# A change to a kernel

A Trainium2 kernel in raw Bass. Each change is traced through the code before it is run; then its result is given, and at the end why.

## The inputs

From the reference program:

~~~python
kernel_name = 'mk_pixart_resid_d1_seqx_r8_e7ac68'
~~~

The reference program's inputs, by name, type and shape:

~~~text
x: float32 [32, 128, 128]
ctx_1024: float32 [32, 128, 128]
condB_pt: float32 [32]
_lenS2: int32 [32]
L0_xcond_W_a: float32 [128, 128]
L0_xcond_W_c: float32 [128, 256]
L0_ffn_W_gate: float32 [128, 8]
L0_ffn_W_in: float32 [8, 128, 512]
L0_ffn_b_in: float32 [8, 512]
L0_ffn_W_out: float32 [8, 512, 128]
L0_ffn_b_out: float32 [8, 128]
~~~

## The kernel

This version passes the check below. Parts that the changes do not touch are left out, as marked.

~~~python
import numpy as np
import concourse.bass as bass
from concourse import mybir
from contextlib import ExitStack
F32 = mybir.dt.float32
F32R = mybir.dt.float32r
# ... lines 7 to 12 stand in the diff
P = 128
NB = 32
GB = 4
NG = NB // GB
NH = 2
HB = NB // NH
HG = NG // NH
E = 8
K = 2
M = 512
MC = M // P
ST = (HB * P * K + E * (P - 1)) // P
T = NH * ST
ROW = 132
# ... lines 27 to 29 left out
UN = 4
WCH = 1024
EPS = 1e-5
WINDOW = 16.0
DEV_POW = 128.0
# ... lines 35 to 41 stand in the diff
        def sem(name):
            return es.enter_context(nc.semaphore(name))
        bank = [es.enter_context(nc.psum_tensor(f"bank{i}", [P, 512], F32)) for i in range(8)]
# ... lines 45 to 56 stand in the diff
        tilei = sb("tilei", [P, ST])
        filler = sb("filler", [P, ROW])
        wa, wc = sb("wa", [P, P]), sb("wc", [P, 2 * P])
        waT, wcT = sb("waT", [P, P]), sb("wcT", [P, 2, P])
# ... lines 61 to 79 stand in the diff
        encT, Gs, Vs = sb("encT", [P, GB, P]), sb("Gs", [P, GB, P]), sb("Vs", [P, 2, GB, P])
        nmax, ssum, rinv = sb("nmax", [P, 2, GB]), sb("ssum", [P, 2, GB]), sb("rinv", [P, 2, GB])
        ex, al, alT = sb("ex", [P, GB, P]), sb("al", [P, GB, P]), sb("alT", [P, GB, P])
# ... lines 83 to 89 stand in the diff
        m1, m2, k1, k2 = (sb(n, [P, HB]) for n in ("m1", "m2", "k1", "k2"))
        md, me, mw = (sb(n, [P, HB]) for n in ("md", "me", "mw"))
        wt = sb("wt", [P, K, NB])
# ... lines 93 to 96 left out
        ecmp, eraw = sb("ecmp", [P, ST, E]), sb("eraw", [P, ST])
        eidf, eidi = sb("eidf", [P, T]), sb("eidi", [P, T], I32)
        xin = [sb(f"xin{i}", [P, ROW]) for i in range(UN)]
        xhi = [sb(f"xhi{i}", [P, P], F32R) for i in range(2)]
# ... lines 101 to 117 stand in the diff
        s_yb = [sem(f"s_yb{a}") for a in range(2)]
        s_out = sem("s_out")
        s_cst, s_id, s_fil2 = sem("s_cst"), sem("s_id"), sem("s_fil2")
# ... lines 121 to 142 stand in the diff
            v = r + d
# ... lines 144 to 164 stand in the diff
                sp.dma_start(xs[:, bass.ds(GB * g, GB), :],
                             x[bass.ds(GB * g, GB)].rearrange("b q h -> q b h")).then_inc(s_x[a], 16)
            def load_ctx(k, a):
# ... lines 168 to 192 stand in the diff
                wait(sp, t_dst, t - UN + 1)
                sp.dma_start(xin[a][:, :], slots[bass.ds(t * P, P), :]).then_inc(s_xin[a], 16)
            sp.wait_ge(s_scat[0], 16 * K * HB)
# ... lines 196 to 212 left out
            ev = eout.rearrange("(p n) d -> p n d", p=P)
# ... lines 214 to 222 left out
        @block.gpsimd
        def _(pool):
            g = nc.gpsimd
# ... lines 226 to 231 stand in the diff
            g.affine_select(out=ident[:, :], in_=ident[:, :], compare_op=ALU.not_equal, fill=1.0,
                            base=0, pattern=[[-1, P]], channel_multiplier=1).then_inc(s_id, 1)
            g.affine_select(out=tri[:, :], in_=tri[:, :], compare_op=ALU.is_gt, fill=0.0,
                            base=0, pattern=[[1, P]], channel_multiplier=-1).then_inc(s_id, 1)
            g.memset(neg[:, :], -1e9).then_inc(s_cst, 1)
            g.memset(ones_b[:, :], 1.0).then_inc(s_cst, 1)
            g.memset(ones8[:, :], 1.0).then_inc(s_cst, 1)
# ... lines 239 to 241 left out
            g.memset(filler[:, 0:P], 0.0).then_inc(s_fil2, 1)
            g.memset(filler[:, P:ROW], SKIP).then_inc(s_fil2, 1)
            g.iota(rows[:, :, TOKEN], [[K, NB]], base=0, channel_multiplier=K * NB,
                   allow_small_or_imprecise_dtypes=True).then_inc(s_cst, 1)
            g.memset(rows[:, :, SECOND + 1:ROW], 0.0).then_inc(s_cst, 1)
            def rstd(mv, ve, rs, a, s_mv, s_ve, s_rs, n):
                pool.wait_ge(s_mv, n)
# ... lines 249 to 303 stand in the diff
                    return
                t = UN * kk + a
                pool.wait_ge(t_y, t + 1)
                pool.wait_ge(t_dst, t + 1)
                wait(pool, s_idle, t)
# ... lines 309 to 417 stand in the diff
                    act.wait_ge(t_xT, t + 1)
                    wait(act, t_up, t - 1)
                    sc.activation(xhi[a % 2][:, :], p_xT[:, 0:P], ACT.Copy).then_inc(t_xhi, 1)
            act.wait_ge(t_xT, 1)
            sc.activation(xhi[0][:, :], p_xT[:, 0:P], ACT.Copy).then_inc(t_xhi, 1)
# ... lines 423 to 431 left out
        def _(dve):
# ... lines 433 to 436 left out
            v.tensor_scalar(w_lo[:, :], ptc[:, :], -WINDOW, 0.0, ALU.add, ALU.max).then_inc(s_w1, 1)
            v.tensor_scalar(dist[:, :], idx[:, :], ptc[:, :], None, ALU.subtract).then_inc(s_w1, 1)
            dve.wait_ge(s_w1, 3)
            v.tensor_scalar(w_hi[:, :], ptc[:, :], WINDOW, lenf[:, :], ALU.add, ALU.min).then_inc(s_w2, 1)
            v.tensor_tensor(dist2[:, :], dist[:, :], dist[:, :], ALU.mult).then_inc(s_w3, 1)
            v.tensor_scalar(below[:, :], idx[:, :], w_lo[:, :], None, ALU.is_lt).then_inc(s_w2, 1)
# ... lines 443 to 455 stand in the diff
            def normalise(dstf, src, mv, rs, a, s_rs, s_done, n):
                dve.wait_ge(s_rs, n)
                for b in range(GB):
                    ins = v.tensor_scalar(dstf(b), src(b), mv[:, a, b, 0:1], rs[:, a, b:b + 1], ALU.subtract, ALU.mult)
                ins.then_inc(s_done, 1)
            def xsrc(g):
                return lambda b: xs[:, bass.ds(GB * g + b, 1), :].squeeze(1) if not isinstance(g, int) else xs[:, GB * g + b, :]
            def stats1(kk, a):
# ... lines 464 to 519 stand in the diff
                step(k, 0)
                step(k, 1)
            links = [0]
            def link(ins):
                links[0] += 1
                ins.then_inc(s_r, 1)
                dve.wait_ge(s_r, links[0])
            def wide(ap):
# ... lines 528 to 534 stand in the diff
                def first_of(src, m, k, oh):
                    link(v.tensor_reduce(m[:, :], src, AX, ALU.max))
                    link(v.tensor_tensor(r1[:, :, :], src, wide(m[:, :]), ALU.is_equal))
                    link(v.tensor_tensor(r2[:, :, :], r1[:, :, :], rev, ALU.mult))
# ... lines 539 to 546 left out
            def place(h):
# ... lines 548 to 572 left out
                v.tensor_tensor(wt[:, 1, n], me[:, :], wt[:, 0, n], ALU.mult).then_inc(s_route, 1)
# ... lines 574 to 576 left out
            step(3, 1)
            step(4, 0)
            step(4, 1)
# ... lines 580 to 608 stand in the diff
            def lo_x(t, a):
# ... lines 610 to 615 stand in the diff
                g = 2 * k + a
                dve.wait_ge(s_yb[a], 16 * (k + 1))
                for j in range(K):
                    if j:
                        dve.wait_ge(s_f1, g + 1)
                    for b in range(GB):
                        xa = xs[:, bass.ds(GB * g + b, 1), :].squeeze(1)
                        ins = v.scalar_tensor_tensor(xa, yb[:, a, K * b + j, :], wt[:, j, bass.ds(GB * g + b, 1)], xa,
# ... lines 624 to 629 left out
        def _(pe):
            mm, tr = nc.tensor.matmul, nc.tensor.transpose
# ... lines 632 to 637 left out
            def transpose4(dst_p, src, s):
                for b in range(GB):
# ... lines 640 to 698 stand in the diff
                    ins.then_inc(q["gate"], 1)
            def rank(h):
                pe.wait_ge(s_cnt, h + 1)
                pe.wait_ge(q["logc"], (HG + 1, NG)[h])
# ... lines 703 to 706 left out
                for n in range(HB):
                    ins = mm(p_cnt, ones_b[:, :], cnt[:, n, :], start=n == 0, stop=n == HB - 1)
# ... lines 709 to 716 left out
            step(3, 1)
            step(4, 0)
            step(4, 1)
# ... lines 720 to 743 stand in the diff
                kk, a, ok = live(k, r, 1, T, UN)
                if ok:
                    x_transpose(UN * kk + a, kk, a)
# ... lines 747 to 767 stand in the diff
    import numpy as _np
    import concourse.bacc as _bacc
    from concourse import mybir as _mybir
    from concourse.bass_utils import run_bass_kernel_spmd as _run
    ins = dict(x=x, ctx=ctx_1024, pt=condB_pt, lens=_lenS2, w_a=L0_xcond_W_a, w_c=L0_xcond_W_c, w_gate=L0_ffn_W_gate,
               w_in=L0_ffn_W_in, b_in=L0_ffn_b_in, w_out=L0_ffn_W_out, b_out=L0_ffn_b_out)
# ... lines 774 to 783 left out
~~~

## The check

Each version is built for the chip and then run in the instruction-level simulator with its race detector on. The run must end, and the outputs must be finite and agree with the reference within bounds. A version can fail by a data race, a semaphore race, a deadlock, NaN or inf, wrong values, a read of memory that it has not written, or a refusal by the build. The simulator fills memory that was never written with NaN and refuses most reads of bytes that still belong to an earlier tile.

## Change 1, to the kernel above

~~~diff
--- before.py
+++ after.py
@@ -7,6 +7,7 @@
 BF16 = mybir.dt.bfloat16
 I32 = mybir.dt.int32
 U32 = mybir.dt.uint32
+U8 = mybir.dt.uint8
 ALU = mybir.AluOpType
 ACT = mybir.ActivationFunctionType
 AX = mybir.AxisListType.X
@@ -35,7 +36,8 @@
 def build(nc, x, ctx_in, pt, lens, w_a, w_c, w_gate, w_in, b_in, w_out, b_out, out):
     slots = nc.dram_tensor("slots", [T * P, ROW], F32, kind="Internal").ap()
     eout = nc.dram_tensor("eout", [NROWS, P], F32, kind="Internal").ap()
-    win_d = nc.dram_tensor("win_d", [NB, 2 * P], F32, kind="Internal").ap()
+    mask_d = nc.dram_tensor("mask_d", [NB, P], U8, kind="Internal").ap()
+    gauss_d = nc.dram_tensor("gauss_d", [NB, P], F32, kind="Internal").ap()
     with ExitStack() as es:
         def sb(name, shape, dt=F32):
             return es.enter_context(nc.sbuf_tensor(name, shape, dt))
@@ -45,12 +47,12 @@
         p_encT = p_G = bank[0]
         p_xnT, p_V, p_log, p_S, p_alT, p_O, p_xmT = bank[1], bank[2], bank[3], bank[4], bank[5], bank[6], bank[7]
         p_rank, p_cnt = bank[3][:, 128:256], bank[3][:, 256:256 + E]
-        p_H, p_hT, p_xT, p_Y = [bank[0], bank[1]], [bank[4], bank[5]], bank[7], bank[6]
+        p_H, p_hT, p_xT, p_Y = [bank[0], bank[1]], [bank[4], bank[5]], bank[7], [bank[6], bank[2]]
         ident = sb("ident", [P, P])
         tri = sb("tri", [P, P], BF16)
         ones_b = sb("ones_b", [P, P], BF16)
         neg = sb("neg", [P, 512])
-        mhalf, epsc = sb("mhalf", [P, GB]), sb("epsc", [P, GB])
+        mhalf, epsc, mone = sb("mhalf", [P, GB]), sb("epsc", [P, GB]), sb("mone", [P, GB])
         revidx = sb("revidx", [P, E])
         caps = sb("caps", [P, 16])
         ones8 = sb("ones8", [P, E])
@@ -61,19 +63,20 @@
         wg = sb("wg", [P, E])
         wraw = sb("wraw", [P, 2, WCH])
         wi_hi, wi_lo = sb("wi_hi", [P, E * M], F32R), sb("wi_lo", [P, E * M], F32R)
-        wo_hi, wo_lo = sb("wo_hi", [P, E * M], F32R), sb("wo_lo", [P, E * M], F32R)
+        wo = sb("wo", [P, E * M])
         binb, boutb = sb("binb", [P, E * M]), sb("boutb", [P, E * P])
         ptc, lenc, lenf = sb("ptc", [NB, 1]), sb("lenc", [NB, 1], I32), sb("lenf", [NB, 1])
         idx = sb("idx", [NB, P])
         w_lo, w_hi = sb("w_lo", [NB, 1]), sb("w_hi", [NB, 1])
         below, dist, dist2 = sb("below", [NB, P]), sb("dist", [NB, P]), sb("dist2", [NB, P])
         above = sb("above", [NB, P])
-        winall = sb("winall", [NB, 2 * P])
+        mask, gauss = sb("mask", [NB, P], U8), sb("gauss", [NB, P])
         xs = sb("xs", [P, NB, P])
         enc = sb("enc", [P, 2, GB, P])
-        win = sb("win", [P, 2, GB, 2, P])
+        mk, gs = sb("mk", [P, 2, GB, P], U8), sb("gs", [P, 2, GB, P])
         st1, mv1 = sb("st1", [P, 2, GB, 6]), sb("mv1", [P, 2, GB, 2])
         ve1, rs1 = sb("ve1", [P, 2, GB]), sb("rs1", [P, 2, GB])
+        mr1, nb1 = sb("mr1", [P, 2, GB]), sb("nb1", [P, 2, GB])
         st2, mv2 = sb("st2", [P, 2, GB, 6]), sb("mv2", [P, 2, GB, 2])
         ve2, rs2 = sb("ve2", [P, 2, GB]), sb("rs2", [P, 2, GB])
         xn, xnT = sb("xn", [P, 2, GB, P]), sb("xnT", [P, 2, GB, P])
@@ -83,7 +86,7 @@
         xm, xmT = sb("xm", [P, 2, GB, P]), sb("xmT", [P, GB, P])
         rows = sb("rows", [P, NB, ROW])
         logits = sb("logits", [P, NB, E])
-        idle_v, idle_p = sb("idle_v", [1, 1]), sb("idle_p", [1, 1])
+        idle_v, idle_p = sb("idle_v", [1, 4]), sb("idle_p", [1, 1])
         r1, r2, r3 = (sb(n, [P, HB, E]) for n in ("r1", "r2", "r3"))
         oh1, oh2 = sb("oh1", [P, HB, E]), sb("oh2", [P, HB, E])
         cnt = sb("cnt", [P, HB, E], BF16)
@@ -101,17 +104,17 @@
         xlo = [sb(f"xlo{i}", [P, P], F32R) for i in range(2)]
         pre = [sb(f"pre{i}", [P, M]) for i in range(2)]
         hid = [sb(f"hid{i}", [P, M]) for i in range(2)]
-        hhi = [sb(f"hhi{i}", [P, M], F32R) for i in range(2)]
-        hlo = [sb(f"hlo{i}", [P, M], F32R) for i in range(2)]
+        hT = [sb(f"hT{i}", [P, M]) for i in range(2)]
         ys = [sb(f"ys{i}", [P, P]) for i in range(UN)]
         dst = [sb(f"dst{i}", [P, 1], U32) for i in range(UN)]
         yb = wraw[:, :, :].rearrange("p a (n d) -> p a n d", d=P)
-        s_par, s_wt, s_win, s_wst = sem("s_par"), sem("s_wt"), sem("s_win"), sem("s_wst")
+        s_par, s_win, s_wst, s_wo = sem("s_par"), sem("s_win"), sem("s_wst"), sem("s_wo")
         s_x = [sem(f"s_x{a}") for a in range(2)]
         s_enc = [sem(f"s_enc{a}") for a in range(2)]
         s_winb = [sem(f"s_winb{a}") for a in range(2)]
         s_wraw = [sem(f"s_wraw{a}") for a in range(2)]
-        s_bias, s_fill = sem("s_bias"), sem("s_fill")
+        s_bias = sem("s_bias")
+        s_fill = [sem(f"s_fill{h}") for h in range(NH)]
         s_scat = [sem(f"s_scat{h}") for h in range(NH)]
         s_xin = [sem(f"s_xin{a}") for a in range(UN)]
         s_yst = [sem(f"s_yst{a}") for a in range(UN)]
@@ -121,22 +124,22 @@
         s_w1, s_w2, s_w3, s_g = sem("s_w1"), sem("s_w2"), sem("s_w3"), sem("s_g")
         s_wT, s_wTc = sem("s_wT"), sem("s_wTc")
         s_whi, s_wlo = sem("s_whi"), sem("s_wlo")
-        names = ("st1 mv1 ve1 rs1 xn st2 mv2 ve2 rs2 xm row Tenc encc Txn xnc G Gc V Vc S msk nmx exp rinv al "
+        names = ("st1 mv1 ve1 rs1 mr1 nb1 xn st2 mv2 ve2 rs2 xm row Tenc encc Txn xnc G Gc V Vc S msk nmx exp rinv al "
                  "Tal alc O tanh x1 Txm xmc gate logc").split()
         q = {n: sem("q_" + n) for n in names}
         s_sec, s_cnt, s_rank = sem("s_sec"), sem("s_cnt"), sem("s_rank")
         s_r, s_ra, s_rp, s_route = sem("s_r"), sem("s_ra"), sem("s_rp"), sem("s_route")
         t_xT, t_xhi, t_xlo, t_up, t_pre, t_gelu = (sem("t_" + n) for n in "xT xhi xlo up pre gelu".split())
-        t_hT, t_hhi, t_hlo, t_down, t_y, t_dst = (sem("t_" + n) for n in "hT hhi hlo down y dst".split())
-        s_idle = sem("s_idle")
+        t_hT, t_hc, t_down, t_y, t_dst = (sem("t_" + n) for n in "hT hc down y dst".split())
+        s_idle, s_rows = sem("s_idle"), sem("s_rows")
         s_f1, s_f2 = sem("s_f1"), sem("s_f2")
         block = es.enter_context(nc.Block())
         def wait(eng, s, value):
             if not (isinstance(value, int) and value <= 0):
                 eng.wait_ge(s, value)
-        def apart(eng):
+        def apart(eng, cell=0):
             if eng is nc.vector:
-                nc.vector.memset(idle_v[:, :], 0.0)
+                nc.vector.memset(idle_v[:, cell:cell + 1], 0.0)
             else:
                 nc.gpsimd.tensor_tensor(idle_p[:, :], mhalf[0:1, 0:1], mhalf[0:1, 0:1], ALU.add).then_inc(s_idle, 1)
         def live(k, r, d, n, u):
@@ -144,21 +147,18 @@
             kk, rr = k + v // u, v % u
             return kk, rr, (not isinstance(kk, int)) or 0 <= kk * u + rr < n
         def tile_loop(eng, step):
-            for r in range(UN):
-                step(0, r)
-            with eng.Fori(1, (T - 2) // UN) as k:
-                for r in range(UN):
-                    step(k, r)
-            for u in range((T - 2) // UN * UN, T + 3):
+            turns = (T - 2 * UN) // UN
+            for u in range(2 * UN - 1):
+                step(u // UN, u % UN)
+            with eng.Fori(1, 1 + turns) as k:
+                for r in range(UN - 1, 2 * UN - 1):
+                    step(k + r // UN, r % UN)
+            for u in range(2 * UN - 1 + turns * UN, T + 3):
                 step(u // UN, u % UN)
         @block.sync
         def _(sp):
             sp.dma_start(ptc[:, :], pt.rearrange("(b o) -> b o", o=1)).then_inc(s_win, 16)
             sp.dma_start(lenc[:, :], lens.rearrange("(b o) -> b o", o=1)).then_inc(s_win, 16)
-            sp.dma_start(xs[:, 0:GB, :], x[0:GB].rearrange("b q h -> q b h")).then_inc(s_x[0], 16)
-            sp.dma_start(wa[:, :], w_a).then_inc(s_par, 16)
-            sp.dma_start(wc[:, :], w_c).then_inc(s_par, 16)
-            sp.dma_start(wg[:, :], w_gate).then_inc(s_par, 16)
             def load_x(k, a):
                 g = 2 * k + a
                 wait(sp, s_x[a], 16 * k)
@@ -168,25 +168,57 @@
                 g = 2 * k + a
                 wait(sp, q["Tenc"], g - 1)
                 sp.dma_start(enc[:, a], ctx_in[bass.ds(GB * g, GB)].rearrange("b l h -> l b h")).then_inc(s_enc[a], 16)
+            def load_window(k, a):
+                g = 2 * k + a
                 wait(sp, q["al"], g - 1)
-                sp.dma_start(win[:, a].rearrange("p b t l -> p (b t l)"),
-                             win_d[bass.ds(GB * g, GB), :].rearrange("b l -> (b l)").partition_broadcast(P)
+                sp.dma_start(mk[:, a].rearrange("p b l -> p (b l)"),
+                             mask_d[bass.ds(GB * g, GB), :].rearrange("b l -> (b l)").partition_broadcast(P)
                              ).then_inc(s_winb[a], 16)
+                sp.dma_start(gs[:, a].rearrange("p b l -> p (b l)"),
+                             gauss_d[bass.ds(GB * g, GB), :].rearrange("b l -> (b l)").partition_broadcast(P)
+                             ).then_inc(s_winb[a], 16)
+            def copy_rows(k, a):
+                g = 2 * k + a
+                sp.wait_ge(q["xm"], g + 1)
+                sp.dma_start(rows[:, bass.ds(GB * g, GB), 0:P], xm[:, a]).then_inc(s_rows, 16)
+                sp.wait_ge(s_rows, 16 * (g + 1))
+            load_x(0, 0)
+            load_ctx(0, 0)
+            sp.dma_start(wa[:, :], w_a).then_inc(s_par, 16)
+            sp.dma_start(wc[:, :], w_c).then_inc(s_par, 16)
+            sp.dma_start(wg[:, :], w_gate).then_inc(s_par, 16)
             load_x(0, 1)
             sp.wait_ge(s_g, 2)
-            sp.dma_start(win_d, winall[:, :]).then_inc(s_wst, 16)
-            sp.wait_ge(s_wst, 16)
-            load_ctx(0, 0)
+            sp.dma_start(mask_d, mask[:, :]).then_inc(s_wst, 16)
+            sp.dma_start(gauss_d, gauss[:, :]).then_inc(s_wst, 16)
+            sp.wait_ge(s_wst, 32)
+            load_window(0, 0)
+            load_ctx(0, 1)
             load_x(1, 0)
-            load_ctx(0, 1)
-            with sp.Fori(1, NG // 2 - 1) as k:
-                load_x(k, 1)
-                load_ctx(k, 0)
-                load_x(k + 1, 0)
-                load_ctx(k, 1)
-            load_x(NG // 2 - 1, 1)
-            load_ctx(NG // 2 - 1, 0)
-            load_ctx(NG // 2 - 1, 1)
+            load_window(0, 1)
+            load_x(1, 1)
+            load_ctx(1, 0)
+            load_x(2, 0)
+            load_window(1, 0)
+            def step(k, r):
+                kk, a, ok = live(k, r, 1, NG, 2)
+                if ok:
+                    load_ctx(kk, a)
+                kk, a, ok = live(k, r, 3, NG, 2)
+                if ok:
+                    load_x(kk, a)
+                kk, a, ok = live(k, r, 1, NG, 2)
+                if ok:
+                    load_window(kk, a)
+                kk, a, ok = live(k, r, -2, NG, 2)
+                if ok:
+                    copy_rows(kk, a)
+            step(1, 0)
+            with sp.Fori(1, 2) as k:
+                step(k, 1)
+                step(k + 1, 0)
+            for st in range(5, NG + 2):
+                step(st // 2, st % 2)
             def load_tile(k, a):
                 t = UN * k + a
                 wait(sp, t_xT, t - UN + 1)
@@ -226,6 +258,7 @@
             g.iota(idx[:, :], [[1, P]], base=0, channel_multiplier=0, allow_small_or_imprecise_dtypes=True).then_inc(s_cst, 1)
             g.memset(mhalf[:, :], -0.5).then_inc(s_cst, 1)
             g.memset(epsc[:, :], EPS).then_inc(s_cst, 1)
+            g.memset(mone[:, :], -1.0).then_inc(s_cst, 1)
             g.memset(ident[:, :], 0.0).then_inc(s_id, 1)
             g.memset(tri[:, :], 1.0).then_inc(s_id, 1)
             pool.wait_ge(s_id, 2)
@@ -249,55 +282,52 @@
                 g.tensor_tensor(ve[:, a], mv[:, a, :, 1], epsc[:, :], ALU.add).then_inc(s_ve, 1)
                 pool.wait_ge(s_ve, n)
                 g.tensor_tensor(rs[:, a], ve[:, a], mhalf[:, :], ALU.pow).then_inc(s_rs, 1)
+            def rstd1(kk, a):
+                n = 2 * kk + a + 1
+                rstd(mv1, ve1, rs1, a, q["mv1"], q["ve1"], q["rs1"], n)
+                pool.wait_ge(q["rs1"], n)
+                g.tensor_tensor(mr1[:, a], mv1[:, a, :, 0], rs1[:, a], ALU.mult).then_inc(q["mr1"], 1)
+                pool.wait_ge(q["mr1"], n)
+                g.tensor_tensor(nb1[:, a], mr1[:, a], mone[:, :], ALU.mult).then_inc(q["nb1"], 1)
             def step(k, r):
-                s = 2 * k + r
                 kk, a, ok = live(k, r, -2, NG, 2)
                 if ok:
-                    gg = 2 * kk + a
-                    rstd(mv2, ve2, rs2, a, q["mv2"], q["ve2"], q["rs2"], gg + 1)
-                kk, a, ok = live(k, r, 1, NG, 2)
-                if ok:
-                    rstd(mv1, ve1, rs1, a, q["mv1"], q["ve1"], q["rs1"], 2 * kk + a + 1)
-                kk, a, ok = live(k, r, -2, NG, 2)
-                if ok:
-                    gg = 2 * kk + a
-                    pool.wait_ge(q["xm"], gg + 1)
-                    g.tensor_copy(rows[:, bass.ds(GB * gg, GB), 0:P], xm[:, a]).then_inc(q["row"], 1)
-            def split(i):
-                a, hi, lo = i % 2, wi_hi, wi_lo
-                if i >= E * M // WCH:
-                    hi, lo = wo_hi, wo_lo
-                c = i % (E * M // WCH) * WCH
-                pool.wait_ge(s_wraw[a], 16 * (i // 2 + 1))
-                g.tensor_copy(hi[:, c:c + WCH], wraw[:, a, :]).then_inc(s_whi, 1)
+                    rstd(mv2, ve2, rs2, a, q["mv2"], q["ve2"], q["rs2"], 2 * kk + a + 1)
+                kk, a, ok = live(k, r, 2, NG, 2)
+                if ok:
+                    rstd1(kk, a)
+            def split(k, a):
+                i = 2 * k + a
+                pool.wait_ge(s_wraw[a], 16 * (k + 1))
+                hi = wi_hi[:, bass.ds(i * WCH, WCH)]
+                g.tensor_copy(hi, wraw[:, a, :]).then_inc(s_whi, 1)
                 pool.wait_ge(s_whi, i + 1)
-                g.tensor_tensor(lo[:, c:c + WCH], wraw[:, a, :], hi[:, c:c + WCH].bitcast(F32), ALU.subtract).then_inc(s_wlo, 1)
+                g.tensor_tensor(wi_lo[:, bass.ds(i * WCH, WCH)], wraw[:, a, :], hi.bitcast(F32), ALU.subtract).then_inc(s_wlo, 1)
             def scatter(h, n0, n1):
                 for n in range(n0, n1):
                     for j in range(K):
                         g.indirect_dma_start(slots, bass.IndirectOffsetOnAxis(ap=slot[:, j, n:n + 1], axis=0),
                                              rows[:, n, :], None).then_inc(s_scat[h], 16)
-            rstd(mv1, ve1, rs1, 0, q["mv1"], q["ve1"], q["rs1"], 1)
+            rstd1(0, 0)
+            rstd1(0, 1)
             step(0, 0)
             step(0, 1)
-            for i in range(2 * E * M // WCH // 2):
-                split(i)
             with pool.Fori(1, 3) as k:
                 step(k, 0)
+                split(k - 1, 0)
                 step(k, 1)
+                split(k - 1, 1)
             step(3, 0)
-            pool.wait_ge(s_fill, 32)
+            pool.wait_ge(s_fill[0], 16)
             pool.wait_ge(s_route, 1)
-            pool.wait_ge(q["row"], HG)
+            pool.wait_ge(s_rows, 16 * HG)
             for i, (k, r) in enumerate(((3, 1), (4, 0), (4, 1))):
-                scatter(0, 3 * i, 3 * i + 3)
+                scatter(0, 2 * i, 2 * i + 2)
                 step(k, r)
-            scatter(0, 9, HB)
-            for i in range(2 * E * M // WCH // 2, 2 * E * M // WCH):
-                split(i)
+            scatter(0, 6, HB)
+            pool.wait_ge(s_fill[1], 16)
             pool.wait_ge(s_route, 2)
-            pool.wait_ge(q["row"], NG)
-            scatter(1, HB, NB)
+            pool.wait_ge(s_rows, 16 * NG)
             def store_y(k, r):
                 kk, a, ok = live(k, r, -3, T, UN)
                 if not ok:
@@ -309,109 +339,110 @@
                 apart(nc.gpsimd)
                 g.indirect_dma_start(eout, bass.IndirectOffsetOnAxis(ap=dst[a][:, :], axis=0), ys[a][:, :], None,
                                      bounds_check=NROWS - 1, oob_is_err=False).then_inc(s_yst[a], 16)
-            tile_loop(pool, store_y)
+            for i in range(HB):
+                scatter(1, HB + i, HB + i + 1)
+                for t in (2 * i, 2 * i + 1):
+                    store_y((t + 3) // UN, (t + 3) % UN)
+            t0 = 2 * HB
+            turns = (T - t0) // UN
+            with pool.Fori(t0 // UN, t0 // UN + turns) as k:
+                for r in range(UN):
+                    store_y(k + (r + 3) // UN, (r + 3) % UN)
+            for t in range(t0 + turns * UN, T):
+                store_y((t + 3) // UN, (t + 3) % UN)
         @block.scalar
         def _(act):
             sc = nc.scalar
             def load_w(i):
-                a = i % 2
+                a, n = i % 2, WCH // M
                 if i >= 2:
                     act.wait_ge(s_wlo, i - 1)
-                    act.wait_ge(s_wraw[a], 16 * (i // 2))
-                dst_w = wraw[:, a, :]
-                n = WCH // M
-                e0 = i % (E // n) * n
-                if i < E // n:
-                    act.dma_start(dst_w.rearrange("p (e m) -> p e m", e=n),
-                                  w_in[e0:e0 + n].rearrange("e d m -> d e m")).then_inc(s_wraw[a], 16)
-                else:
-                    act.dma_start(dst_w.rearrange("p (ec d) -> p ec d", d=P),
-                                  w_out[e0:e0 + n].rearrange("e (c m) d -> m (e c) d", m=P)).then_inc(s_wraw[a], 16)
-            load_w(0)
-            load_w(1)
+                act.dma_start(wraw[:, a, :].rearrange("p (e m) -> p e m", e=n),
+                              w_in[i * n:(i + 1) * n].rearrange("e d m -> d e m")).then_inc(s_wraw[a], 16)
+            def fill(h):
+                act.dma_start(slots.rearrange("(h p j) d -> h p j d", h=NH, p=P)[h],
+                              filler[:, :].unsqueeze(1).to_broadcast([P, ST, ROW])).then_inc(s_fill[h], 16)
             act.wait_ge(s_w3, 1)
-            sc.activation(winall[:, P:2 * P], dist2[:, :], ACT.Exp, scale=-1.0 / DEV_POW).then_inc(s_g, 1)
-            act.wait_ge(s_fil2, 2)
-            sl = slots.rearrange("(p j) d -> p j d", p=P)
-            for h in range(2):
-                act.dma_start(sl[:, ST * h:ST * (h + 1), :],
-                              filler[:, :].unsqueeze(1).to_broadcast([P, ST, ROW])).then_inc(s_fill, 16)
-            act.dma_start(binb[:, :], b_in.rearrange("e m -> (e m)").partition_broadcast(P)).then_inc(s_bias, 16)
-            act.dma_start(boutb[:, :], b_out.rearrange("e m -> (e m)").partition_broadcast(P)).then_inc(s_bias, 16)
+            sc.activation(gauss[:, :], dist2[:, :], ACT.Exp, scale=-1.0 / DEV_POW).then_inc(s_g, 1)
             act.wait_ge(s_wT, 3)
             for c in range(3):
                 sc.activation(waT[:, :] if c == 0 else wcT[:, c - 1, :], bank[1][:, c * P:(c + 1) * P],
                               ACT.Copy).then_inc(s_wTc, 1)
-            def evac(dst_ap, src, s_in, s_done, n, s_free=None, v=0):
+            def evac(dst_ap, src, s_in, s_done, n):
                 act.wait_ge(s_in, n)
-                if s_free is not None:
-                    wait(act, s_free, v)
                 sc.activation(dst_ap, src.rearrange("p (b c) -> p b c", b=GB), ACT.Copy).then_inc(s_done, 1)
+            def norm1(kk, a):
+                g = 2 * kk + a
+                act.wait_ge(q["nb1"], g + 1)
+                for b in range(GB):
+                    ins = sc.activation(xn[:, a, b, :], xs[:, bass.ds(GB * g + b, 1), :].squeeze(1), ACT.Identity,
+                                        scale=rs1[:, a, b:b + 1], bias=nb1[:, a, b:b + 1])
+                ins.then_inc(q["xn"], 1)
             def step(k, r):
-                kk, a, ok = live(k, r, -2, NG, 2)
-                if ok:
-                    gg = 2 * kk + a
-                    act.wait_ge(q["O"], gg + 1)
+                k0, a0, ok0 = live(k, r, 0, NG, 2)
+                k1, a1, ok1 = live(k, r, -1, NG, 2)
+                k2, a2, ok2 = live(k, r, -2, NG, 2)
+                kn, an, okn = live(k, r, 1, NG, 2)
+                g0, g1, g2 = 2 * k0 + a0, 2 * k1 + a1, 2 * k2 + a2
+                if ok0:
+                    evac(encT[:, :, :], p_encT[:, :], q["Tenc"], q["encc"], g0 + 1)
+                    evac(xnT[:, a0], p_xnT[:, :], q["Txn"], q["xnc"], g0 + 1)
+                    evac(Gs[:, :, :], p_G[:, :], q["G"], q["Gc"], g0 + 1)
+                    evac(Vs[:, a0], p_V[:, :], q["V"], q["Vc"], g0 + 1)
+                if ok1:
+                    evac(alT[:, :, :], p_alT[:, :], q["Tal"], q["alc"], g1 + 1)
+                if okn:
+                    norm1(kn, an)
+                if ok1:
+                    act.wait_ge(q["O"], g1 + 1)
                     sc.activation(p_O[:, :], p_O[:, :], ACT.Tanh).then_inc(q["tanh"], 1)
-                kk, a, ok = live(k, r, 0, NG, 2)
-                if ok:
-                    gg = 2 * kk + a
-                    evac(encT[:, :, :], p_encT[:, :], q["Tenc"], q["encc"], gg + 1, q["V"], gg)
-                kk, a, ok = live(k, r, -1, NG, 2)
-                if ok:
-                    gg = 2 * kk + a
-                    act.wait_ge(q["nmx"], gg + 1)
-                    wait(act, q["al"], gg)
+                if ok2:
+                    evac(xmT[:, :, :], p_xmT[:, :], q["Txm"], q["xmc"], g2 + 1)
+                if ok0:
+                    act.wait_ge(q["nmx"], g0 + 1)
                     for b in range(GB):
-                        ins = sc.activation(ex[:, b, :], p_S[:, b * P:(b + 1) * P], ACT.Exp, bias=nmax[:, a, b:b + 1],
-                                            accum_out=ssum[:, a, b:b + 1])
+                        ins = sc.activation(ex[:, b, :], p_S[:, b * P:(b + 1) * P], ACT.Exp, bias=nmax[:, a0, b:b + 1],
+                                            accum_out=ssum[:, a0, b:b + 1])
                     ins.then_inc(q["exp"], 1)
-                kk, a, ok = live(k, r, 0, NG, 2)
-                if ok:
-                    gg = 2 * kk + a
-                    evac(xnT[:, a], p_xnT[:, :], q["Txn"], q["xnc"], gg + 1, q["O"], gg - 1)
-                    evac(Gs[:, :, :], p_G[:, :], q["G"], q["Gc"], gg + 1, q["S"], gg)
-                    evac(Vs[:, a], p_V[:, :], q["V"], q["Vc"], gg + 1, q["O"], gg - 1)
-                kk, a, ok = live(k, r, -1, NG, 2)
-                if ok:
-                    gg = 2 * kk + a
-                    evac(alT[:, :, :], p_alT[:, :], q["Tal"], q["alc"], gg + 1, q["O"], gg)
-                kk, a, ok = live(k, r, -2, NG, 2)
-                if ok:
-                    gg = 2 * kk + a
-                    evac(xmT[:, :, :], p_xmT[:, :], q["Txm"], q["xmc"], gg + 1, q["gate"], gg)
-                    act.wait_ge(q["gate"], gg + 1)
-                    sc.activation(logits[:, bass.ds(GB * gg, GB), :],
+                if ok2:
+                    act.wait_ge(q["gate"], g2 + 1)
+                    sc.activation(logits[:, bass.ds(GB * g2, GB), :],
                                   p_log[:, 0:GB * E].rearrange("p (b e) -> p b e", b=GB), ACT.Copy).then_inc(q["logc"], 1)
-            pieces = 2 * E * M // WCH
+            def gate_exp(h):
+                act.wait_ge(s_ra, h + 1)
+                sc.activation(me[:, :], md[:, :], ACT.Exp).then_inc(s_rp, 1)
+            norm1(0, 0)
             step(0, 0)
+            act.wait_ge(s_fil2, 2)
+            load_w(0)
+            load_w(1)
+            fill(0)
             step(0, 1)
-            for i in range(2, pieces // 2):
-                load_w(i)
+            act.dma_start(wo[:, :].rearrange("p (ec d) -> p ec d", d=P),
+                          w_out.rearrange("e (c m) d -> m (e c) d", m=P)).then_inc(s_wo, 16)
             with act.Fori(1, 3) as k:
                 step(k, 0)
                 step(k, 1)
-            def gate_exp(h):
-                act.wait_ge(s_ra, h + 1)
-                sc.activation(me[:, :], md[:, :], ACT.Exp).then_inc(s_rp, 1)
-            for k in (3, 4):
-                step(k, 0)
-                if k == 3:
-                    gate_exp(0)
-                step(k, 1)
+            load_w(2)
+            load_w(3)
+            fill(1)
+            act.dma_start(binb[:, :], b_in.rearrange("e m -> (e m)").partition_broadcast(P)).then_inc(s_bias, 16)
+            act.dma_start(boutb[:, :], b_out.rearrange("e m -> (e m)").partition_broadcast(P)).then_inc(s_bias, 16)
+            step(3, 0)
+            gate_exp(0)
+            step(3, 1)
+            step(4, 0)
+            step(4, 1)
             gate_exp(1)
-            for i in range(pieces // 2, pieces):
-                load_w(i)
             def tile_step(k, r):
                 kk, a, ok = live(k, r, -1, T, UN)
                 if ok:
                     t = UN * kk + a
                     act.wait_ge(t_pre, t + 1)
-                    wait(act, t_hT, t - 1)
                     sc.activation(hid[a % 2][:, :], pre[a % 2][:, :], ACT.Gelu).then_inc(t_gelu, 1)
                     act.wait_ge(t_hT, t + 1)
                     wait(act, t_down, t - 1)
-                    sc.activation(hhi[a % 2][:, :], p_hT[a % 2][:, :], ACT.Copy).then_inc(t_hhi, 1)
+                    sc.activation(hT[a % 2][:, :], p_hT[a % 2][:, :], ACT.Copy).then_inc(t_hc, 1)
                 kk, a, ok = live(k, r, 1, T, UN)
                 if ok:
                     t = UN * kk + a
@@ -443,13 +474,13 @@
             dve.wait_ge(s_w2, 2)
             v.tensor_scalar(above[:, :], idx[:, :], w_hi[:, :], None, ALU.is_gt).then_inc(s_w2, 1)
             dve.wait_ge(s_w2, 3)
-            v.tensor_tensor(winall[:, 0:P], above[:, :], below[:, :], ALU.max).then_inc(s_g, 1)
+            v.tensor_tensor(mask[:, :], above[:, :], below[:, :], ALU.max).then_inc(s_g, 1)
             def stats(src, st, mv, a, s_st, s_mv, n):
                 for b in range(GB):
                     ins = v.bn_stats(st[:, a, b, :], src(b))
                 ins.then_inc(s_st, 1)
                 dve.wait_ge(s_st, n)
-                apart(nc.vector)
+                apart(nc.vector, 2 if st is st1 else 3)
                 for b in range(GB):
                     ins = v.bn_aggr(mv[:, a, b, :], st[:, a, b, :])
                 ins.then_inc(s_mv, 1)
@@ -464,56 +495,41 @@
                 g = 2 * kk + a
                 dve.wait_ge(s_x[a], 16 * (kk + 1))
                 stats(xsrc(g), st1, mv1, a, q["st1"], q["mv1"], g + 1)
-            def norm1(kk, a):
-                g = 2 * kk + a
-                wait(dve, q["Txn"], g - 1)
-                normalise(lambda b: xn[:, a, b, :], xsrc(g), mv1, rs1, a, q["rs1"], q["xn"], g + 1)
             def step(k, r):
-                kk, a, ok = live(k, r, -1, NG, 2)
-                if ok:
-                    g = 2 * kk + a
-                    dve.wait_ge(q["S"], g + 1)
-                    dve.wait_ge(s_winb[a], 16 * (kk + 1))
-                    apart(nc.vector)
-                    sv = p_S[:, :].rearrange("p (b l) -> p b l", b=GB)
-                    v.copy_predicated(sv, win[:, a, :, 0, :].bitcast(I32), neg[:, :].rearrange("p (b l) -> p b l", b=GB)
-                                      ).then_inc(q["msk"], 1)
-                    dve.wait_ge(q["msk"], g + 1)
-                    v.tensor_reduce(nmax[:, a, :], sv, AX, ALU.max, negate=True).then_inc(q["nmx"], 1)
-                kk, a, ok = live(k, r, -2, NG, 2)
-                if ok:
-                    g = 2 * kk + a
-                    dve.wait_ge(q["tanh"], g + 1)
-                    v.tensor_tensor(xs[:, bass.ds(GB * g, GB), :], p_O[:, :].rearrange("p (b h) -> p b h", b=GB),
-                                    xs[:, bass.ds(GB * g, GB), :], ALU.add).then_inc(q["x1"], 1)
-                    dve.wait_ge(q["x1"], g + 1)
-                    apart(nc.vector)
-                    stats(xsrc(g), st2, mv2, a, q["st2"], q["mv2"], g + 1)
-                kk, a, ok = live(k, r, -1, NG, 2)
-                if ok:
-                    g = 2 * kk + a
-                    dve.wait_ge(q["exp"], g + 1)
-                    v.reciprocal(rinv[:, a, :], ssum[:, a, :]).then_inc(q["rinv"], 1)
-                    dve.wait_ge(q["rinv"], g + 1)
-                    wait(dve, q["Tal"], g)
+                k0, a0, ok0 = live(k, r, 0, NG, 2)
+                k1, a1, ok1 = live(k, r, -1, NG, 2)
+                k2, a2, ok2 = live(k, r, -2, NG, 2)
+                kn, an, okn = live(k, r, 2, NG, 2)
+                g0, g1, g2 = 2 * k0 + a0, 2 * k1 + a1, 2 * k2 + a2
+                if ok2:
+                    dve.wait_ge(q["tanh"], g2 + 1)
+                    v.tensor_tensor(xs[:, bass.ds(GB * g2, GB), :], p_O[:, :].rearrange("p (b h) -> p b h", b=GB),
+                                    xs[:, bass.ds(GB * g2, GB), :], ALU.add).then_inc(q["x1"], 1)
+                    dve.wait_ge(q["x1"], g2 + 1)
+                    apart(nc.vector, 0)
+                    stats(xsrc(g2), st2, mv2, a2, q["st2"], q["mv2"], g2 + 1)
+                if ok1:
+                    dve.wait_ge(q["exp"], g1 + 1)
+                    v.reciprocal(rinv[:, a1, :], ssum[:, a1, :]).then_inc(q["rinv"], 1)
+                    dve.wait_ge(q["rinv"], g1 + 1)
                     for b in range(GB):
-                        ins = v.scalar_tensor_tensor(al[:, b, :], ex[:, b, :], rinv[:, a, b:b + 1], win[:, a, b, 1, :],
+                        ins = v.scalar_tensor_tensor(al[:, b, :], ex[:, b, :], rinv[:, a1, b:b + 1], gs[:, a1, b, :],
                                                      ALU.mult, ALU.mult)
                     ins.then_inc(q["al"], 1)
-                kk, a, ok = live(k, r, 1, NG, 2)
-                if ok:
-                    stats1(kk, a)
-                kk, a, ok = live(k, r, -2, NG, 2)
-                if ok:
-                    g = 2 * kk + a
-                    wait(dve, q["row"], g)
-                    wait(dve, q["Txm"], g)
-                    normalise(lambda b: xm[:, a, b, :], xsrc(g), mv2, rs2, a, q["rs2"], q["xm"], g + 1)
-                kk, a, ok = live(k, r, 1, NG, 2)
-                if ok:
-                    norm1(kk, a)
+                if ok2:
+                    normalise(lambda b: xm[:, a2, b, :], xsrc(g2), mv2, rs2, a2, q["rs2"], q["xm"], g2 + 1)
+                if ok0:
+                    dve.wait_ge(q["S"], g0 + 1)
+                    dve.wait_ge(s_winb[a0], 32 * (k0 + 1))
+                    apart(nc.vector, 1)
+                    sv = p_S[:, :].rearrange("p (b l) -> p b l", b=GB)
+                    v.copy_predicated(sv, mk[:, a0], neg[:, :].rearrange("p (b l) -> p b l", b=GB)).then_inc(q["msk"], 1)
+                    dve.wait_ge(q["msk"], g0 + 1)
+                    v.tensor_reduce(nmax[:, a0, :], sv, AX, ALU.max, negate=True).then_inc(q["nmx"], 1)
+                if okn:
+                    stats1(kn, an)
             stats1(0, 0)
-            norm1(0, 0)
+            stats1(0, 1)
             step(0, 0)
             step(0, 1)
             with dve.Fori(1, 3) as k:
@@ -528,7 +544,7 @@
                 return ap.unsqueeze(2).to_broadcast([P, HB, E])
             def route(h):
                 dve.wait_ge(q["logc"], HG * (h + 1))
-                dve.wait_ge(s_cst, 11)
+                dve.wait_ge(s_cst, 12)
                 n = slice(HB * h, HB * (h + 1))
                 lg = logits[:, n, :]
                 rev = revidx[:, :].unsqueeze(1).to_broadcast([P, HB, E])
@@ -580,29 +596,26 @@
             route(1)
             place(1)
             def tile_step(k, r):
+                kk, a, ok = live(k, r, 0, T, UN)
+                if ok:
+                    dve.reg_load(expert[a], eidi[0:1, bass.ds(UN * kk + a, 1)])
                 kk, a, ok = live(k, r, -3, T, UN)
                 if ok:
                     t = UN * kk + a
+                    wait(dve, s_yst[a], 16 * kk)
                     dve.wait_ge(s_xin[a], 16 * (kk + 1))
-                    wait(dve, s_yst[a], 16 * kk)
                     v.tensor_scalar(dst[a][:, :], xin[a][:, SECOND:SECOND + 1], eidf[:, bass.ds(t, 1)],
                                     xin[a][:, TOKEN:TOKEN + 1], ALU.is_equal, ALU.add).then_inc(t_dst, 1)
-                    ev = dve.value_load(eidi[0:1, bass.ds(t, 1)], min_val=0, max_val=E - 1)
+                    ev = dve.snap(expert[a], min_val=0, max_val=E - 1)
                     dve.wait_ge(t_down, t + 1)
-                    v.tensor_tensor(ys[a][:, :], p_Y[:, 0:P], boutb[:, bass.ds(ev * P, P)], ALU.add).then_inc(t_y, 1)
+                    v.tensor_tensor(ys[a][:, :], p_Y[a % 2][:, 0:P], boutb[:, bass.ds(ev * P, P)], ALU.add).then_inc(t_y, 1)
                 kk, a, ok = live(k, r, 0, T, UN)
                 if ok:
                     t = UN * kk + a
-                    ev = dve.value_load(eidi[0:1, bass.ds(t, 1)], min_val=0, max_val=E - 1)
+                    ev = dve.snap(expert[a], min_val=0, max_val=E - 1)
                     dve.wait_ge(t_up, t + 1)
                     wait(dve, t_gelu, t - 1)
                     v.tensor_tensor(pre[a % 2][:, :], p_H[a % 2][:, :], binb[:, bass.ds(ev * M, M)], ALU.add).then_inc(t_pre, 1)
-                kk, a, ok = live(k, r, -1, T, UN)
-                if ok:
-                    t = UN * kk + a
-                    dve.wait_ge(t_hhi, t + 1)
-                    v.tensor_tensor(hlo[a % 2][:, :], p_hT[a % 2][:, :], hhi[a % 2][:, :].bitcast(F32),
-                                    ALU.subtract).then_inc(t_hlo, 1)
                 kk, a, ok = live(k, r, 1, T, UN)
                 if ok:
                     lo_x(UN * kk + a, a)
@@ -610,6 +623,7 @@
                 dve.wait_ge(t_xhi, t + 1)
                 v.tensor_tensor(xlo[a % 2][:, :], p_xT[:, 0:P], xhi[a % 2][:, :].bitcast(F32), ALU.subtract).then_inc(t_xlo, 1)
             dve.wait_ge(s_bias, 32)
+            expert = [dve.alloc_register(f"expert{a}") for a in range(UN)]
             lo_x(0, 0)
             tile_loop(dve, tile_step)
             def combine(k, a):
@@ -640,59 +654,43 @@
                     ins = tr(dst_p[:, b * P:(b + 1) * P], src[:, b, :], ident[:, :])
                 ins.then_inc(s, 1)
             def step(k, r):
-                kk, a, ok = live(k, r, 0, NG, 2)
-                if ok:
-                    g = 2 * kk + a
-                    pe.wait_ge(s_enc[a], 16 * (kk + 1))
-                    wait(pe, q["Gc"], g)
-                    transpose4(p_encT, enc[:, a], q["Tenc"])
-                    pe.wait_ge(q["xn"], g + 1)
-                    wait(pe, q["xnc"], g)
-                    transpose4(p_xnT, xn[:, a], q["Txn"])
-                    pe.wait_ge(q["encc"], g + 1)
+                k0, a0, ok0 = live(k, r, 0, NG, 2)
+                k1, a1, ok1 = live(k, r, -1, NG, 2)
+                k2, a2, ok2 = live(k, r, -2, NG, 2)
+                g0, g1, g2 = 2 * k0 + a0, 2 * k1 + a1, 2 * k2 + a2
+                if ok0:
+                    pe.wait_ge(s_enc[a0], 16 * (k0 + 1))
+                    transpose4(p_encT, enc[:, a0], q["Tenc"])
+                    pe.wait_ge(q["xn"], g0 + 1)
+                    transpose4(p_xnT, xn[:, a0], q["Txn"])
+                    pe.wait_ge(q["encc"], g0 + 1)
                     mm(p_G[:, :], waT[:, :], encT[:, :, :].rearrange("p b l -> p (b l)"), start=True, stop=True).then_inc(q["G"], 1)
-                    wait(pe, q["Vc"], g)
+                    wait(pe, q["Vc"], g0)
                     for b in range(GB):
                         ins = mm(p_V[:, b * P:(b + 1) * P], encT[:, b, :], wcT[:, 0, :], start=True, stop=True)
                     ins.then_inc(q["V"], 1)
-                kk, a, ok = live(k, r, -1, NG, 2)
-                if ok:
-                    g = 2 * kk + a
-                    pe.wait_ge(q["al"], g + 1)
-                    wait(pe, q["alc"], g)
+                if ok1:
+                    pe.wait_ge(q["al"], g1 + 1)
                     transpose4(p_alT, al, q["Tal"])
-                kk, a, ok = live(k, r, 0, NG, 2)
-                if ok:
-                    g = 2 * kk + a
-                    pe.wait_ge(q["xnc"], g + 1)
-                    pe.wait_ge(q["Gc"], g + 1)
-                    wait(pe, q["exp"], g)
+                if ok0:
+                    pe.wait_ge(q["xnc"], g0 + 1)
+                    pe.wait_ge(q["Gc"], g0 + 1)
                     for b in range(GB):
-                        ins = mm(p_S[:, b * P:(b + 1) * P], xnT[:, a, b, :], Gs[:, b, :], start=True, stop=True)
+                        ins = mm(p_S[:, b * P:(b + 1) * P], xnT[:, a0, b, :], Gs[:, b, :], start=True, stop=True)
                     ins.then_inc(q["S"], 1)
-                kk, a, ok = live(k, r, -2, NG, 2)
-                if ok:
-                    g = 2 * kk + a
-                    pe.wait_ge(q["xm"], g + 1)
-                    wait(pe, q["xmc"], g)
-                    transpose4(p_xmT, xm[:, a], q["Txm"])
-                kk, a, ok = live(k, r, -1, NG, 2)
-                if ok:
-                    g = 2 * kk + a
-                    pe.wait_ge(q["alc"], g + 1)
-                    pe.wait_ge(q["Vc"], g + 1)
-                    wait(pe, q["x1"], g)
+                if ok1:
+                    pe.wait_ge(q["alc"], g1 + 1)
+                    pe.wait_ge(q["Vc"], g1 + 1)
                     for b in range(GB):
                         o = p_O[:, b * P:(b + 1) * P]
-                        mm(o, xnT[:, a, b, :], wcT[:, 1, :], start=True, stop=False)
-                        ins = mm(o, alT[:, b, :], Vs[:, a, b, :], start=False, stop=True)
+                        mm(o, xnT[:, a1, b, :], wcT[:, 1, :], start=True, stop=False)
+                        ins = mm(o, alT[:, b, :], Vs[:, a1, b, :], start=False, stop=True)
                     ins.then_inc(q["O"], 1)
-                kk, a, ok = live(k, r, -2, NG, 2)
-                if ok:
-                    g = 2 * kk + a
-                    pe.wait_ge(q["xmc"], g + 1)
-                    wait(pe, q["logc"], g)
-                    if isinstance(g, int) and g == HG + 1:
+                if ok2:
+                    pe.wait_ge(q["xm"], g2 + 1)
+                    transpose4(p_xmT, xm[:, a2], q["Txm"])
+                    pe.wait_ge(q["xmc"], g2 + 1)
+                    if isinstance(g2, int) and g2 == HG + 1:
                         pe.wait_ge(s_route, 1)
                     for b in range(GB):
                         ins = mm(p_log[:, b * E:(b + 1) * E], xmT[:, b, :], wg[:, :], start=True, stop=True)
@@ -720,24 +718,25 @@
             rank(1)
             def x_transpose(t, kk, a):
                 pe.wait_ge(s_xin[a], 16 * (kk + 1))
-                wait(pe, t_xlo, t)
                 tr(p_xT[:, 0:P], xin[a][:, 0:P], ident[:, :]).then_inc(t_xT, 1)
+            expert = [pe.alloc_register(f"expert{a}") for a in range(UN)]
             def tile_step(k, r):
                 kk, a, ok = live(k, r, 0, T, UN)
                 if ok:
                     t = UN * kk + a
-                    ev = pe.value_load(eidi[0:1, bass.ds(t, 1)], min_val=0, max_val=E - 1)
+                    ev = pe.snap(expert[a], min_val=0, max_val=E - 1)
                     pe.wait_ge(t_xlo, t + 1)
-                    wait(pe, t_pre, t - 1)
                     h = p_H[a % 2][:, :]
                     mm(h, xhi[a % 2][:, :], wi_hi[:, bass.ds(ev * M, M)], start=True, stop=False)
-                    mm(h, xhi[a % 2][:, :], wi_lo[:, bass.ds(ev * M, M)], start=False, stop=False)
-                    mm(h, xlo[a % 2][:, :], wi_hi[:, bass.ds(ev * M, M)], start=False, stop=True).then_inc(t_up, 1)
+                    mm(h, xlo[a % 2][:, :], wi_hi[:, bass.ds(ev * M, M)], start=False, stop=False)
+                    mm(h, xhi[a % 2][:, :], wi_lo[:, bass.ds(ev * M, M)], start=False, stop=True).then_inc(t_up, 1)
+                kk, a, ok = live(k, r, 1, T, UN)
+                if ok:
+                    pe.reg_load(expert[a], eidi[0:1, bass.ds(UN * kk + a, 1)])
                 kk, a, ok = live(k, r, -1, T, UN)
                 if ok:
                     t = UN * kk + a
                     pe.wait_ge(t_gelu, t + 1)
-                    wait(pe, t_hlo, t - 1)
                     for c in range(MC):
                         ins = tr(p_hT[a % 2][:, c * P:(c + 1) * P], hid[a % 2][:, c * P:(c + 1) * P], ident[:, :])
                     ins.then_inc(t_hT, 1)
@@ -747,21 +746,19 @@
                 kk, a, ok = live(k, r, -2, T, UN)
                 if ok:
                     t = UN * kk + a
-                    ev = pe.value_load(eidi[0:1, bass.ds(t, 1)], min_val=0, max_val=E - 1)
-                    pe.wait_ge(t_hlo, t + 1)
-                    wait(pe, t_y, t)
-                    y = p_Y[:, 0:P]
+                    ev = pe.snap(expert[a], min_val=0, max_val=E - 1)
+                    pe.wait_ge(t_hc, t + 1)
                     for c in range(MC):
-                        hh, hl = hhi[a % 2][:, c * P:(c + 1) * P], hlo[a % 2][:, c * P:(c + 1) * P]
-                        mm(y, hh, wo_hi[:, bass.ds(ev * M + c * P, P)], start=c == 0, stop=False)
-                        mm(y, hh, wo_lo[:, bass.ds(ev * M + c * P, P)], start=False, stop=False)
-                        ins = mm(y, hl, wo_hi[:, bass.ds(ev * M + c * P, P)], start=False, stop=c == MC - 1)
+                        ins = mm(p_Y[a % 2][:, 0:P], hT[a % 2][:, c * P:(c + 1) * P], wo[:, bass.ds(ev * M + c * P, P)],
+                                 start=c == 0, stop=c == MC - 1)
                     ins.then_inc(t_down, 1)
-            pe.wait_ge(s_wlo, 2 * E * M // WCH)
+            pe.wait_ge(s_wlo, E * M // WCH)
+            pe.wait_ge(s_wo, 16)
             pe.wait_ge(q["Gc"], NG)
             pe.wait_ge(q["x1"], NG)
             pe.wait_ge(q["xmc"], NG)
             x_transpose(0, 0, 0)
+            pe.reg_load(expert[0], eidi[0:1, 0:1])
             tile_loop(pe, tile_step)
 def kernel(x, ctx_1024, condB_pt, _lenS2, L0_xcond_W_a, L0_xcond_W_c, L0_ffn_W_gate, L0_ffn_W_in, L0_ffn_b_in,
            L0_ffn_W_out, L0_ffn_b_out):
~~~

### Trace

1. Hunks in order.
- Header and DRAM: `U8`; `win_d` becomes `mask_d` (U8) and `gauss_d` (F32).
- Banks: `p_Y` becomes `[bank[6], bank[2]]`. New buffers `mone`, `wo`, `mask`, `gauss`, `mk`, `gs`, `mr1`, `nb1`, `hT`; the split `wo_hi/wo_lo`, `hhi`, `hlo` go.
- Semaphores: `s_wo`, `s_fill[h]`, `mr1`, `nb1`, `t_hc`, `s_rows`.
- `tile_loop`: prologue 2*UN-1 steps, loop, tail to T+3.
- SP: loads reordered, `copy_rows` by DMA.
- Pool: `rstd1`, `split(k, a)` inside the Fori, scatters mixed with `store_y`.
- ACT: `norm1` moved here; `load_w(2)`, `load_w(3)` after its Fori.
- DVE: `stats1` two groups ahead, many waits dropped, expert registers.
- PE: waits dropped, plain F32 down product.

2. Sizes. E*M = 4096, NB = 32, NG = 8, HG = 4. `wo` takes 16 KiB where `wo_hi` and `wo_lo` took 32 KiB, and `hT` replaces two buffers. Space shrinks, so no sum is needed.

3. Does the fill match the slots? `slots.rearrange("(h p j) d -> h p j d", ...)[h]` covers rows h*P*ST to (h+1)*P*ST. `load_tile` reads `slots[bass.ds(t * P, P), :]`, so half 0 is tiles 0..ST-1, the first P*ST rows. `scatter(0)` waits on `s_fill[0]` and `scatter(1)` on `s_fill[1]`. Closed.

4. Window: `load_window` issues two DMAs of 16 onto `s_winb[a]`, and DVE waits `32 * (k0 + 1)`. The next pair of that parity waits `wait(sp, q["al"], g - 1)`, which follows DVE's read of `gs` and, earlier in DVE order, of `mk`. `mask` and `gauss` are stored after `sp.wait_ge(s_g, 2)`, and `sp.wait_ge(s_wst, 32)` precedes the reload. Closed.

5. PSUM waits removed in the group loop.
- bank 0, group g: PE passed `pe.wait_ge(q["Gc"], g0 + 1)` for g-1 before this transpose. Closed.
- `p_S`: PE passes `al` of g-1 before writing S of g, and `al` follows `exp`. Closed.
- `p_O`, group g1: `pe.wait_ge(q["al"], g1 + 1)`; DVE makes that `al` after `x1` of g1-1 in the same step. Closed.
- `p_log`: `xmc` of g2 comes on ACT after `logc` of g2-1. Closed.
- `xnT[a]`, `Vs[a]`: `Txn` and `V` of g+2 come on PE after O of g. The Trainium skill's tensor engine page says matmuls complete in program order, so this holds.

6. Tile loop. `p_H[t%2]` is reused after `t_xlo` of t, which DVE issues after `pre` of t-1. `p_Y[t%2]` for tile t-2 at PE step t: the same `xlo` comes after DVE's step t-1, which read y of t-4. `hT` waits on `t_down`. Expert registers: PE loads slot t+1 and reads t-2, which differ modulo 4. DVE loads slot t and reads t-3, also different. Closed.

7. `xm[:, a]`: the old wait on `q["row"]` is gone; `copy_rows` now reads `xm` by DMA. What orders xm of g after the copy of g-2? SP step s runs ctx s+1, x s+3, window s+1, then copy s-2 and its wait. For g = 2: copy 0 is last in SP step 2. DVE writes xm 2 in step 4, before `msk` of group 4. Its predecessors use x 5 and window 3, both issued in SP step 2 before copy 0. Loads of SP step 3 (ctx 4, x 6, window 4) are not needed. No printed edge orders copy 0 before xm 2. It is a possible WAR race, though two whole steps lie between.

8. Weight pieces: E*M // WCH = 4, so i = 0..3. ACT issues `load_w(0)` and `load_w(1)` after `step(0, 0)`, raising `s_wraw[0]` and `s_wraw[1]` to 16 each. `load_w(2)` and `load_w(3)` stand after `with act.Fori(1, 3)`, i.e. after ACT steps s = 2, 3, 4, 5.

9. Pool's Fori, trip k = 1: `step(1, 0)` (s=2), `split(0, 0)` needs `s_wraw[0]` 16: met. `step(1, 1)` (s=3), `split(0, 1)` needs `s_wraw[1]` 16: met. `s_wlo` reaches 2.
Trip k = 2: `step(2, 0)` (s=4) makes rs2 of group 2 and nb1 of group 6. Then `split(1, 0)`: `pool.wait_ge(s_wraw[a], 16 * (k + 1))` asks `s_wraw[0]` >= 32. Only `load_w(2)` brings that.

10. Can ACT reach `load_w(2)` while Pool waits there? ACT must finish `step(2, 1)`, s = 5. There `live(k, r, -2, ...)` gives g2 = 3, and `evac(xmT[:, :, :], p_xmT[:, :], q["Txm"], q["xmc"], g2 + 1)` waits `Txm` >= 4. PE's fourth `Txm` follows `pe.wait_ge(q["xm"], g2 + 1)`, i.e. xm of group 3. DVE's `normalise(..., q["rs2"], q["xm"], g2 + 1)` waits `rs2` >= 4. Pool makes rs2 of group 3 in `step(2, 1)`, which stands after `split(1, 0)`.

11. Is there another producer? `s_wraw` is raised in `load_w` alone among the printed lines, and the yb loads have `s_yb`. `rs2` of group 3 comes only from Pool's s = 5 step. The cycle is closed: Pool waits for ACT's DMA, ACT for PE, PE for DVE, DVE for Pool. Timing cannot break it.

12. Other new operands: a U8 predicate for `copy_predicated` and a U8 output of `tensor_tensor` in SBUF; the Trainium skill does not say that either is refused. `norm1`'s scale and bias are `[P, 1]` pointers, which ACTIVATE takes.

13. Ranking: the cycle of steps 9 to 11 arises on every schedule, in the second trip of Pool's loop. The unordered `xm` reuse of step 7 touches earlier bytes but needs a late DMA to do harm; it is a rival if the detector reports it first. The forecast is a hang.

Verdict before the run: it deadlocks (chance of passing: 3 in 100).

### Result

The version failed with a data race.

~~~text
RaceCondition: Single-core race (core 0)
WRITE(xm) without proper synchronization with prior op READ(xm) that updates s_rows to 16, but this WRITE only waited on s_rows >= 0. The prior op is SDMA packets on HWDGE queue of SP (qSPDynamicHW) engines 0,1,2,3,4,5,6,7,8,9,10,11,12,13,14,15 (#25 on engine 0).
Prior Instruction I-88 :  SP DMACopy wait:S[q_xm]>=1 out=[dt.float32@rows_set:[[4224, 128], [132, 4], [1, 128]]] in=[dt.float32@xm_set:[[1024, 128], [128, 4], [1, 128]]] queue=qSPDynamicHW mode=Copy oob_is_err=True cce_op=AluOpType.bypass single_packet=False ant_dge_precooked=False  update:S[s_rows]+=16
Current Instruction I-1534 : DVE TensorScalarPtr wait:S[q_rs2]>=R[DVE_tmp_1476] out=[dt.float32@xm_set:[[1024, 128], [1, 128]]] in=[dt.float32@xs_set:R[DVE_tmp_1486][[4096, 128], [1, 128]], dt.float32@mv2_set:[[16, 128], [1, 1]], dt.float32@rs2_set:[[8, 128], [1, 1]]] op0=AluOpType.subtract reverse0=False op1=AluOpType.mult reverse1=False apply_transpose=False is_tensor_scalar_addr=False is_scalar_tensor_tensor=False is_tensor_tensor_scan=False negate_second_output=False 
~~~

## Trying a fix

Step 7 found this: SP's I-88 is `copy_rows` of group 0 raising `s_rows` to 16; DVE's I-1534 writes `xm` of group 2 with no `s_rows` wait. DVE must wait for earlier copies. Steps 8 to 11's cycle, still hidden, needs `load_w(2)` and `load_w(3)` earlier.

~~~diff
--- before.py
+++ after.py
@@ -421,9 +421,10 @@
             act.dma_start(wo[:, :].rearrange("p (ec d) -> p ec d", d=P),
                           w_out.rearrange("e (c m) d -> m (e c) d", m=P)).then_inc(s_wo, 16)
-            with act.Fori(1, 3) as k:
+            for k in (1, 2):
                 step(k, 0)
                 step(k, 1)
-            load_w(2)
-            load_w(3)
+                if k == 1:
+                    load_w(2)
+                    load_w(3)
             fill(1)
             act.dma_start(binb[:, :], b_in.rearrange("e m -> (e m)").partition_broadcast(P)).then_inc(s_bias, 16)
@@ -518,4 +519,5 @@
                     ins.then_inc(q["al"], 1)
                 if ok2:
+                    wait(dve, s_rows, 16 * g2)
                     normalise(lambda b: xm[:, a2, b, :], xsrc(g2), mv2, rs2, a2, q["rs2"], q["xm"], g2 + 1)
                 if ok0:
~~~

The wait of `16 * g2` covers the copies through group g2-1, whose inputs DVE finished one step earlier, so no cycle arises, and its value is never negative. ACT now issues the last two weight loads after s = 3, when Pool's first two splits can complete; Pool's second trip is then fed. The risk is a further hidden fault, in the tile loop or the lines left out, where many waits were dropped. Chance of passing: 77 in 100.

The patched version failed with a data race.

~~~text
PsumBankConflict: PSUM bank conflict (core 0): PE WRITE(bank2) and the earlier DVE READ(bank2) both use PSUM bank 2, partitions 0-31, and nothing orders them: the earlier instruction is DVE instruction #638 and engine PE is only synchronized with DVE instructions through #636. Two engines may not access one 2048-byte PSUM bank within the same 32-partition quadrant at the same time, reads included and whether or not their bytes overlap (here partitions 0-127 on DVE and 0-127 on PE): the bank is one single-ported RAM per partition and the hardware does not arbitrate. On trn2 the NEFF runs to completion and NRT reports TRAINIUM_NC_ERROR_TYPE_PSUM_COLLISION (NRT_EXEC_COMPLETED_WITH_ERR, code 1004), a colliding read can return corrupted data and a colliding Activation or DVE write is mostly dropped; measured for every pairing of a PE write, an Activation read or write and a DVE read or write in one block, clean across quadrants and across banks. Order the two with a semaphore wait, or put them on different banks. (neuron-cc's scheduler fences such pairs, in a pass concourse does not run; 
~~~

### A second try, on top of the first

The `xm` race is gone and a second fault that it hid now shows; the message, cut at its end, names PE's write and DVE's read of bank 2. Odd tiles use it through `p_Y[a % 2]`. The change dropped PE's `wait(pe, t_y, t)`, leaving order to `t_xlo`, as step 6 argued. At step 79 of the tail T = 78 has passed: PE runs neither the up product nor the hT transpose, so neither `t_xlo` nor `t_gelu` is waited on. Its down product of tile 77 waits only on `t_hc`, while DVE may still read tile 75 in its step 78. That read is likely #638, and #636 `pre` of tile 77. A repair must wait for y of tile t-2, that is `t_y` >= t-1, at the down product, which covers the tail and keeps both banks in use.

~~~diff
--- before.py
+++ after.py
@@ -751,4 +751,5 @@
                     ev = pe.snap(expert[a], min_val=0, max_val=E - 1)
                     pe.wait_ge(t_hc, t + 1)
+                    wait(pe, t_y, t - 1)
                     for c in range(MC):
                         ins = mm(p_Y[a % 2][:, 0:P], hT[a % 2][:, c * P:(c + 1) * P], wo[:, bass.ds(ev * M + c * P, P)],
~~~

DVE makes y of t-2 one step before PE needs it, from a down product two PE steps earlier, so the wait closes no cycle; tiles 0 and 1 skip it. In the tail, `p_hT` is still ordered through `t_gelu`, `hT` through `t_down`, and the group loop's last PSUM writes keep their chains. The run failed late in the tile loop, so what remains is the combine, the left-out lines and the values, with plain F32 down products. Chance of passing: 85 in 100.

The patched version passed the check.

The run confirms that neither message returns; the first edits were tested only together, and no version ran on a chip. The `t_y` wait cures the bank fault. `16 * g2` orders more than needed: `16 * (g2 - 1)`, kept off negative values, would do, so overlap with copy g2-1 is given up, as is ACT's `Fori`. "needs `load_w(2)` and `load_w(3)` earlier" is too strong: only the late `load_w(2)` closes the cycle, since `split(1, 1)` stands after `step(2, 1)`, and moving `split(1, 0)` after `step(2, 1)` would also break it.

## Why change 1 failed

The race rule, from the message and confirmed by the code: the write to `xm` must follow the completion of the DMA that last read that half. Change 1 removed `wait(dve, q["row"], g)`, which gave that order in the passing kernel, where Pool did the copy.

The second fault's rule is in its message: two engines may not access one bank and quadrant at once. In the passing kernel `wait(pe, t_y, t)` kept that rule for bank 6, then the only `p_Y`; change 1 added bank 2 and dropped the wait.

A chip would be exposed to the `xm` race too: the Trainium skill's DMA page makes the completion semaphore the ordering a kernel author has. A late copy would put group 2 values in group 0 rows; the rest of step 2, step 3 and the start of step 4 stand between, and no run on a chip showed whether a copy is ever that late.

The trace in hindsight. Step 7 found the reported race, and its argument holds, but it was called possible and in need of "a late DMA". Its "two whole steps lie between" is one too many: only step 3 stands whole between xm 0 and xm 2. The checker asks only for an order. Step 13 therefore ranked wrongly. xm 2 needs the third `rs2`, made by Pool's `step(2, 0)`, which stands before `split(1, 0)`. The race is met before the hang.

The cycle of steps 9 to 11 follows from the code, but no run showed it: the first try mended it together with the race, and its run got as far as the tile loop's tail.

Step 6 closed `p_Y` wrongly for the last tile, as the second run showed. Its argument needs the `t_xlo` wait of the tile two later, which tiles 76 and 77 lack. For tile 76 the `t_gelu` wait of tile 77, in the same PE step, still gives the order; tile 77 has neither.

To carry over. When a change drops a buffer-reuse wait or hands the read to another engine or a DMA, look for a chain from that read's completion to the next write of the same bytes, and rank a missing chain by whether the write is issued before any hang. Check dropped waits in the tail steps too, where the instructions that stood in for them no longer run.
